# Attention operand staging: block-diagonal q built on GpSimd with a mask, replicated k/q rows loaded by one DMA, and a separate padded v tile per batch element

A Trainium2 kernel in raw Bass, reviewed for correctness before it was run.

## The reference

~~~python
import numpy as np
import jax
import jax.numpy as jnp
def _softmax(x, axis=-1):
    return jax.nn.softmax(x, axis=axis)
def _gelu(x):
    return jax.nn.gelu(x, approximate=True)
def _silu(x):
    return jax.nn.silu(x)
def _sigmoid(x):
    return jax.nn.sigmoid(x)
def _layernorm(x, axis=-1, eps=1e-05):
    m = jnp.mean(x, axis=axis, keepdims=True)
    v = jnp.var(x, axis=axis, keepdims=True)
    return (x - m) / jnp.sqrt(v + eps)
def _scatter_add(tgt, idx, src, axis=0):
    return tgt.at[idx].add(src)
def _segment_sum(src, seg, n):
    return jax.ops.segment_sum(src, seg, n)
kernel_name = 'mk_early_fusion_d1_tok_img512_r4_6033d2'
def setup_inputs(seed: int=0):
    np.random.seed(seed)
    _w = jnp.asarray
    def _rec_inputs():
        import jax
        import jax.numpy as jnp
        _rk = jax.random.key(seed)
        x = -0.000147625 + 0.999875 * jax.random.normal(jax.random.fold_in(_rk, 1), (64, 3, 224, 224), jnp.float32)
        txt = 0.00355565 + 0.408319 * jax.random.normal(jax.random.fold_in(_rk, 2), (64, 128, 128), jnp.float32)
        return (x, txt)
    x, txt = _rec_inputs()
    def _L0_tok_setup():
        import jax, jax.numpy as jnp
        import numpy as np
        N_PATCHES = 8
        PATCH = 28
        C = 3
        IN_D = C * PATCH * PATCH
        HID = 128
        SEQ = N_PATCHES * N_PATCHES + 1
        def _positional_embedding(seq_len, dim):
            i = np.arange(seq_len)[:, None].astype(np.float32)
            j = np.arange(dim)[None, :].astype(np.float32)
            ang = i / np.power(100000.0, j / dim)
            pe = np.where(j % 2 == 0, np.sin(ang), np.cos(ang))
            return jnp.asarray(pe, dtype=jnp.float32)
        key = jax.random.key(seed)
        k1, k2, k3, k4 = jax.random.split(key, 4)
        B = 64
        X = jax.random.normal(k1, (B, C, 224, 224), dtype=jnp.float32)
        bound = 1.0 / np.sqrt(IN_D)
        W = jax.random.uniform(k2, (HID, IN_D), minval=-bound, maxval=bound, dtype=jnp.float32)
        b = jax.random.uniform(k3, (HID,), minval=-bound, maxval=bound, dtype=jnp.float32)
        class_token = jax.random.uniform(k4, (1, HID), dtype=jnp.float32)
        pos_embed = _positional_embedding(SEQ, HID)
        return {'X': X, 'W': W, 'b': b, 'class_token': class_token, 'pos_embed': pos_embed}
    _L0_tok_all = _L0_tok_setup()
    _L0_tok_in = {k: v for k, v in _L0_tok_all.items() if k in ('W', 'b', 'class_token', 'pos_embed')}
    del _L0_tok_all
    def _L0_attn_setup():
        import jax, jax.numpy as jnp
        import numpy as np
        NUM_HEADS = 8
        NUM_GROUPS = 32
        EPS = 0.0001
        def group_norm(x, scale, bias):
            b, l, c = x.shape
            xg = x.reshape(b, l, NUM_GROUPS, c // NUM_GROUPS)
            mean = jnp.mean(xg, axis=(1, 3), keepdims=True)
            var = jnp.var(xg, axis=(1, 3), keepdims=True)
            xg = (xg - mean) * jax.lax.rsqrt(var + EPS)
            return xg.reshape(b, l, c) * scale + bias
        key = jax.random.key(seed)
        ks = jax.random.split(key, 6)
        bs, L, C = (4, 256, 128)
        hf = C // NUM_HEADS
        x = jax.random.normal(ks[0], (bs, L, C), dtype=jnp.float32)
        W_qkv = jax.random.normal(ks[1], (C, C * 2), dtype=jnp.float32) * (1.0 / C)
        gn_qkv_scale = jnp.ones((C * 2,), dtype=jnp.float32)
        gn_qkv_bias = jnp.zeros((C * 2,), dtype=jnp.float32)
        rel_emb = jax.random.normal(ks[2], (hf * 2, 2 * L - 1), dtype=jnp.float32) * (1.0 / hf)
        gn_out_scale = jnp.ones((C,), dtype=jnp.float32)
        gn_out_bias = jnp.zeros((C,), dtype=jnp.float32)
        return {'x': x, 'W_qkv': W_qkv, 'gn_qkv_scale': gn_qkv_scale, 'gn_qkv_bias': gn_qkv_bias, 'rel_emb': rel_emb, 'gn_out_scale': gn_out_scale, 'gn_out_bias': gn_out_bias}
    _L0_attn_all = _L0_attn_setup()
    _L0_attn_in = {k: v for k, v in _L0_attn_all.items() if k in ('W_qkv', 'gn_qkv_scale', 'gn_qkv_bias', 'rel_emb', 'gn_out_scale', 'gn_out_bias')}
    del _L0_attn_all
    def _L0_ffn_setup():
        import jax, jax.numpy as jnp
        import numpy as np
        K = 2
        key = jax.random.key(seed)
        ks = jax.random.split(key, 6)
        B, T, d, E, dff = (2, 512, 128, 8, 512)
        x = jax.random.normal(ks[0], (B, T, d), dtype=jnp.float32)
        Wg = jax.random.normal(ks[1], (d, E), dtype=jnp.float32) * 0.02
        W1 = jax.random.normal(ks[2], (E, d, dff), dtype=jnp.float32) * 0.02
        b1 = jnp.zeros((E, dff), dtype=jnp.float32)
        W2 = jax.random.normal(ks[3], (E, dff, d), dtype=jnp.float32) * 0.02
        b2 = jnp.zeros((E, d), dtype=jnp.float32)
        return {'x': x, 'Wg': Wg, 'W1': W1, 'b1': b1, 'W2': W2, 'b2': b2}
    _L0_ffn_all = _L0_ffn_setup()
    _L0_ffn_in = {k: v for k, v in _L0_ffn_all.items() if k in ('Wg', 'W1', 'b1', 'W2', 'b2')}
    del _L0_ffn_all
    return {'x': x, 'txt': txt, 'L0_tok_W': _L0_tok_in['W'], 'L0_tok_b': _L0_tok_in['b'], 'L0_tok_class_token': _L0_tok_in['class_token'], 'L0_tok_pos_embed': _L0_tok_in['pos_embed'], 'L0_attn_W_qkv': _L0_attn_in['W_qkv'], 'L0_attn_gn_qkv_scale': _L0_attn_in['gn_qkv_scale'], 'L0_attn_gn_qkv_bias': _L0_attn_in['gn_qkv_bias'], 'L0_attn_rel_emb': _L0_attn_in['rel_emb'], 'L0_attn_gn_out_scale': _L0_attn_in['gn_out_scale'], 'L0_attn_gn_out_bias': _L0_attn_in['gn_out_bias'], 'L0_ffn_Wg': _L0_ffn_in['Wg'], 'L0_ffn_W1': _L0_ffn_in['W1'], 'L0_ffn_b1': _L0_ffn_in['b1'], 'L0_ffn_W2': _L0_ffn_in['W2'], 'L0_ffn_b2': _L0_ffn_in['b2']}
def reference(x, txt, L0_tok_W, L0_tok_b, L0_tok_class_token, L0_tok_pos_embed, L0_attn_W_qkv, L0_attn_gn_qkv_scale, L0_attn_gn_qkv_bias, L0_attn_rel_emb, L0_attn_gn_out_scale, L0_attn_gn_out_bias, L0_ffn_Wg, L0_ffn_W1, L0_ffn_b1, L0_ffn_W2, L0_ffn_b2):
    import jax
    import jax.numpy as jnp
    def _L0_tok_ref(X, W, b, class_token, pos_embed):
        import jax, jax.numpy as jnp
        import numpy as np
        N_PATCHES = 8
        PATCH = 28
        C = 3
        IN_D = C * PATCH * PATCH
        HID = 128
        SEQ = N_PATCHES * N_PATCHES + 1
        def _positional_embedding(seq_len, dim):
            i = np.arange(seq_len)[:, None].astype(np.float32)
            j = np.arange(dim)[None, :].astype(np.float32)
            ang = i / np.power(100000.0, j / dim)
            pe = np.where(j % 2 == 0, np.sin(ang), np.cos(ang))
            return jnp.asarray(pe, dtype=jnp.float32)
        B = X.shape[0]
        patches = X.reshape(B, C, N_PATCHES, PATCH, N_PATCHES, PATCH)
        patches = patches.transpose(0, 2, 4, 1, 3, 5).reshape(B, N_PATCHES * N_PATCHES, IN_D)
        tokens = jnp.einsum('bpi,hi->bph', patches, W) + b
        cls = jnp.broadcast_to(class_token[None, :, :], (B, 1, HID))
        tokens = jnp.concatenate([cls, tokens], axis=1)
        return tokens * pos_embed[None, :, :]
    def _L0_attn_ref(x, W_qkv, gn_qkv_scale, gn_qkv_bias, rel_emb, gn_out_scale, gn_out_bias):
        import jax, jax.numpy as jnp
        import numpy as np
        NUM_HEADS = 8
        NUM_GROUPS = 32
        EPS = 0.0001
        def group_norm(x, scale, bias):
            b, l, c = x.shape
            xg = x.reshape(b, l, NUM_GROUPS, c // NUM_GROUPS)
            mean = jnp.mean(xg, axis=(1, 3), keepdims=True)
            var = jnp.var(xg, axis=(1, 3), keepdims=True)
            xg = (xg - mean) * jax.lax.rsqrt(var + EPS)
            return xg.reshape(b, l, c) * scale + bias
        bs, L, C = x.shape
        hf = C // NUM_HEADS
        qkv = x @ W_qkv
        qkv = group_norm(qkv, gn_qkv_scale, gn_qkv_bias)
        qkv = qkv.reshape(bs, L, NUM_HEADS, hf * 2).transpose((0, 2, 3, 1))
        q = qkv[:, :, :hf // 2]
        k = qkv[:, :, hf // 2:hf]
        v = qkv[:, :, hf:]
        rel_idx = jnp.arange(L)[:, None] - jnp.arange(L)[None, :] + (L - 1)
        rpe = rel_emb[:, rel_idx]
        rpe_q = rpe[:hf // 2]
        rpe_k = rpe[hf // 2:hf]
        rpe_v = rpe[hf:]
        logits = jnp.einsum('bhdi,bhdj->bhij', q, k) + jnp.einsum('bhdi,dij->bhij', q, rpe_k) + jnp.einsum('bhdi,dij->bhij', k, rpe_q)
        attn = jax.nn.softmax(logits, axis=3).astype(jnp.float32)
        wv = jnp.einsum('bhij,bhdj->bhdi', attn, v)
        wve = jnp.einsum('bhij,dij->bhdi', attn, rpe_v)
        out = (wv + wve).transpose((0, 3, 1, 2)).reshape(bs, L, C)
        return group_norm(out, gn_out_scale, gn_out_bias)
    def _L0_ffn_ref(x, Wg, W1, b1, W2, b2):
        import jax, jax.numpy as jnp
        import numpy as np
        K = 2
        logits = jnp.einsum('btd,de->bte', x, Wg)
        probs = jax.nn.softmax(logits, axis=-1)
        top_p, _top_i = jax.lax.top_k(probs, K)
        top_p = top_p / jnp.sum(top_p, axis=-1, keepdims=True)
        b2_sum = jnp.sum(b2, axis=0)
        out = jnp.zeros_like(x)
        for i in range(K):
            w_in = x * top_p[..., i:i + 1]
            h = jax.nn.gelu(jnp.einsum('btd,edf->ebtf', w_in, W1) + b1[:, None, None, :], approximate=False)
            out = out + jnp.einsum('ebtf,efd->btd', h, W2) + b2_sum
        return out
    h = _L0_tok_ref(x, L0_tok_W, L0_tok_b, L0_tok_class_token, L0_tok_pos_embed)
    h = jnp.concatenate([h, txt], axis=1)
    h = h + _L0_attn_ref(_layernorm(h, axis=-1), L0_attn_W_qkv, L0_attn_gn_qkv_scale, L0_attn_gn_qkv_bias, L0_attn_rel_emb, L0_attn_gn_out_scale, L0_attn_gn_out_bias)
    h = h + _L0_ffn_ref(_layernorm(h, axis=-1), L0_ffn_Wg, L0_ffn_W1, L0_ffn_b1, L0_ffn_W2, L0_ffn_b2)
    return h
_drawn_inputs = setup_inputs
def setup_inputs(seed=0):
    import zlib
    import numpy as np
    out = dict(_drawn_inputs(seed))
    spreads = {'L0_attn_gn_qkv_scale': (1.0, 0.2),
     'L0_attn_gn_qkv_bias': (0.0, 0.1),
     'L0_attn_gn_out_scale': (1.0, 0.2),
     'L0_attn_gn_out_bias': (0.0, 0.1),
     'L0_ffn_b1': (0.0, 0.1),
     'L0_ffn_b2': (0.0, 0.1)}
    factors = {}
    for name, (base, spread) in spreads.items():
        noise = np.random.default_rng([zlib.crc32(name.encode()), seed]).standard_normal(out[name].shape)
        drawn = base * np.exp(spread * noise) if base else spread * noise
        out[name] = jnp.asarray(drawn.astype(out[name].dtype))
    for name, factor in factors.items():
        out[name] = (out[name] * factor).astype(out[name].dtype)
    return out
~~~

## The kernel before

This version passed the check below.

Parts that the change does not touch are left out, as marked.

~~~python
from contextlib import ExitStack
import concourse.bass as bass
from concourse import mybir
F32 = mybir.dt.float32
F32R = mybir.dt.float32r
BF16 = mybir.dt.bfloat16
ACT = mybir.ActivationFunctionType
ALU = mybir.AluOpType
AX = mybir.AxisListType.X
P = 128
B, C_IN, IMG = 64, 3, 224
NP_, PATCH = 8, 28
NPATCH = NP_ * NP_
ROWS = C_IN * PATCH
TXT = 128
L = 1 + NPATCH + TXT
PAIRS = B // 2
T2 = 2 * L
H, HD, DK = 8, 16, 8
BH = 2 * H
OCT = 25
LP = 8 * OCT
RW = 2 * L - 1
GRP = 4
NG = (OCT + GRP - 1) // GRP
JC = [(0, 128), (128, L - 128)]
E, FF = 8, 512
NF = E * FF // P
RING = 4
LAG = 3
SUM_LAG = 2
GT = [(0, 97), (97, 97), (194, 96), (290, 96)]
GO = [0, 97, L, L + 96]
GW = 97
LN_EPS, GN_EPS = 1e-5, 1e-4
NB0 = 4
NT0 = B // NB0
PARTS0 = 4
CO = {}
_at = 0
for _n, _w in (("ident", P), ("ones", P), ("g8", P), ("g4", P), ("mask_r", 8), ("mask_q", 8), ("place", HD + HD + HD)):
    CO[_n] = (_at, _w)
    _at += _w
NCONST = _at
EARLY = "txt mean1 var1 inv1 bc1 proj gmean gvar gaff".split()
OUTPUT = "w2t ot otr ocopy".split()
SCHEDULE = (
    "c c c c am0 c am1 c am2 c am3 vt0 hkeep log0 log1 log2 log3 log4 log5 log6 log7 log8 "
    "log9 log10 log11 log12 c c tr0 tr1 rel0 tr2 rel1 tr3 rel2 tr4 rel3 tr5 rel4 tr6 rel5 rel6 "
    "c pv0 c vt1 rec0 pv1 c rec1 place0 txt place1 c c omean mean1 c ovar c var1 oaff c inv1 oh2 c bc1 mean2 c c "
    "var2 proj c inv2 c "
    "gmean bc2 c gvar c gate c gaff c gate2 c top c c bcast w2t xin w2t w2t ot a otr a ocopy hres a"
).split()
AHEAD = SCHEDULE.count("a")
assert SCHEDULE.count("c") + AHEAD == NF and SCHEDULE.count("w2t") == LAG and AHEAD <= LAG
FILLS = (OCT + 1) // 2
N_QS, N_AS = 16 * BH, 16 * 8
LOGS = 4
def is_first(t):
    return isinstance(t, int) and t == 0
def resident(nc, ctx):
    sb = lambda n, s: ctx.enter_context(nc.sbuf_tensor(n, s, F32))
    return dict(
        con=sb("con", [P, NCONST]),
        wq_z=sb("wq_z", [P, 192]),
        wk_z=sb("wk_z", [P, 192]),
        wv_s=sb("wv_s", [P, P]),
        vec=sb("vec", [P, 16]),
        pos_s=sb("pos_s", [P, 1 + NPATCH]),
# ... lines 70 to 75 left out
        const_in=ctx.enter_context(nc.semaphore("const_in")))
N_CONST = 16 * (15 + 8)
def patch_embed(nc, a, tok_scratch, R):
    with ExitStack() as ctx:
        sb = lambda n, s, d=F32: ctx.enter_context(nc.sbuf_tensor(n, s, d))
        sem = lambda n: ctx.enter_context(nc.semaphore(n))
# ... lines 82 to 87 left out
        ps = [ctx.enter_context(nc.psum_tensor(f"tok_ps{i}", [P, 512], F32)) for i in range(2)]
# ... lines 89 to 94 left out
        QS = PATCH // PARTS0
        def load(sp, i, slot):
            for b in range(NB0):
                for c in range(C_IN):
                    src = a["x"][bass.ds(i * NB0 + b, 1), c, :, :].rearrange("b (y r) w -> r (b y) w", r=PATCH)
                    dst = xt[c * PATCH:(c + 1) * PATCH, slot, b * NP_ * IMG:(b + 1) * NP_ * IMG]
                    sp.dma_start(dst.rearrange("r (y w) -> r y w", w=IMG), src).then_inc(x_in[slot], 16)
        def store(sp, i, slot):
            sp.wait_ge(tok_copied, i + 3)
# ... lines 104 to 122 left out
        @block.gpsimd
        def _(pool):
            for x in (wt_hi, wt_lo):
                nc.gpsimd.memset(x[64:P, :, :].bitcast(F32), 0.0).then_inc(zeroed, 1)
# ... lines 127 to 141 left out
        @block.scalar
        def _(act):
            vec = R["vec"]
            for dst, src in [(R["con"][:, :], a["consts"]), (R["wq_z"][:, 64:128], a["wq"]), (R["wk_z"][:, 64:128], a["wk"]),
# ... lines 146 to 148 left out
                             (R["b2_s"][:, :], a["b2"]), (R["w2_s"][:, :, :], a["w2"]), (R["rv"][:, :], a["rel_v"])]:
                act.dma_start(dst, src).then_inc(R["const_in"], 16)
            for r in range(8):
                c0 = 126 - r
                act.dma_start(R["rw"][r:P - 7 + r:8, :], a["rel_rev"][:, c0:c0 + RW]).then_inc(R["const_in"], 16)
            act.wait_ge(w_in, 16)
            act.wait_ge(zeroed, 4)
            nc.scalar.activation(wt_hi[0:ROWS, :, :], wt, ACT.Copy).then_inc(w_hi_ready, 1)
            def copy_tokens(k, slot):
                act.wait_ge(part_used, k * (2 * PARTS0) + (slot + 2) * PARTS0)
                act.wait_ge(tok_out[slot], k * 16 + 16)
                nc.scalar.activation(tok[:, slot, :], ps[slot][:, 0:n], ACT.Copy).then_inc(tok_copied, 1)
            def split(k, slot, before_last):
                act.wait_ge(x_in[slot], (k + 1) * (16 * C_IN * NB0))
                for q in range(PARTS0):
                    act.wait_ge(part_used, k * (2 * PARTS0) + slot * PARTS0 + q + 1)
                    if q == PARTS0 - 1:
                        before_last()
                    nc.scalar.activation(xh[0:ROWS, q * QS:(q + 1) * QS, :], part_of(slot, q), ACT.Copy).then_inc(hi_ready, 1)
            split(0, 0, lambda: None)
            split(0, 1, lambda: copy_tokens(0, 0))
# ... lines 170 to 190 left out
def fused_block(nc, txt, w1, tok_scratch, u_scratch, out, R):
    with ExitStack() as ctx:
        sb = lambda n, s, d=F32: ctx.enter_context(nc.sbuf_tensor(n, s, d))
        sem = lambda n: ctx.enter_context(nc.semaphore(n))
        con, wq_z, wk_z, wv_s, vec, pos_s, wg_s, b1_s, b2_s, rv, w2_s, rw = (
            R[n] for n in "con wq_z wk_z wv_s vec pos_s wg_s b1_s b2_s rv w2_s rw".split())
        K = {n: con[:, a:a + w] for n, (a, w) in CO.items()}
# ... lines 198 to 207 left out
        t2 = sb("t2", [P, 2 * LP])
        e1 = sb("e1", [P, 2 * LP])
        e2 = sb("e2", [P, 2 * LP])
        q_f, k_f = sb("q_f", [P, LP]), sb("k_f", [P, LP])
        st, st_o = sb("st", [P, 4, 6]), sb("st_o", [P, 2, 6])
        mv, mv_o = sb("mv", [P, 4, 2]), sb("mv_o", [P, 2, 2])
        gst, gst_o = (sb(n, [P, 7, 4]) for n in ("gst", "gst_o"))
        q_bd = sb("q_bd", [P, OCT, BH, 8])
        a_rep = sb("a_rep", [P, BH, LP])
        a_bd = sb("a_bd", [P, OCT, BH, 8])
        mx = sb("mx", [P, 32])
        lp = sb("lp", [P, OCT, L])
        pr = [sb(f"probs{c}", [P, OCT, BH, 8]) for c in range(2)]
        v_pad = sb("v_pad", [P, 2, H, 32])
        one_pad = sb("one_pad", [P, 2, 32])
        top8 = sb("top8", [P, 4, 8])
        dl = sb("dl", [P, 8])
        wait_slot = sb("wait_slot", [P, 4])
        ep = sb("ep", [P, 8])
        rs1, rs2 = sb("rs1", [P, 4]), sb("rs2", [P, 4])
        rs1_t, ep_t = sb("rs1_t", [4, GW]), sb("ep_t", [8, GW])
        rs2_t = ep_t[0:4, :]
        x_hi = sb("x_hi", [P, T2], F32R)
        x_lo = sb("x_lo", [P, T2], F32R)
        ratio = sb("ratio", [P, T2])
        hres = sb("hres", [P, T2])
        gelu1 = sb("gelu1", [P, RING, T2])
        gelu2 = sb("gelu2", [P, RING, T2])
# ... lines 236 to 238 left out
        bank = [ctx.enter_context(nc.psum_tensor(f"bank{i}", [P, 512], F32)) for i in range(8)]
        zb, yb, lg, pv, misc = bank[0:2], bank[2], bank[3:5], bank[5:7], bank[7]
        lt = bank[3:7]
        LN = {"1": (misc, e1, e2, rs1, rs1_t), "2": (pv[0], t1, t2, rs2, rs2_t)}
# ... lines 243 to 247 left out
        S = {n: sem(n) for n in names}
# ... lines 249 to 252 left out
        GS, GB, OS, OB, BT, CL = vec[:, 0:4], vec[:, 4:8], vec[:, 8:9], vec[:, 9:10], vec[:, 10:11], vec[:, 11:12]
        V2 = lambda t: t[:, 0:T2]
        block = ctx.enter_context(nc.Block())
        def turn(attend, mlp, end, n, late, early):
            f, ahead, w = AHEAD, 0, NF - LAG
            for s in SCHEDULE:
# ... lines 259 to 273 left out
                elif late is not None:
                    attend(s, late)
        def turns(eng, attend, mlp, end, setup=lambda: None):
            for s in EARLY:
                attend(s, 0)
# ... lines 279 to 284 left out
        def ring_wait(eng, sem_, f, n):
            if f >= RING or not is_first(n):
                eng.wait_ge(sem_, n * NF + f - RING + 1)
        @block.sync
        def _(sp):
            def tokens(t, spread_free=lambda: None):
                sp.dma_start(tok[:, :, :], tok_scratch[:, bass.ds(t * 2, 2), :]).then_inc(S["tok_in"], 16)
                spread_free()
                sp.dma_start(txt_s[:, :, :], txt[bass.ds(t * 2, 2), :, :].rearrange("b t c -> t b c")).then_inc(S["tok_in"], 16)
            def spread(t):
                sp.wait_ge(S["norm"], t * 4 + 2)
                for src, x in enumerate((k_f, q_f)):
                    sp.dma_start(u_scratch[:, src, :, :], x[:, :]).then_inc(S["u_out"], 16)
                for bh in range(BH):
                    rows = slice(DK * bh, DK * bh + DK)
                    sp.dma_start(q_bd[rows, :, bh, :], q_f[rows, :].rearrange("p (o r) -> p o r", r=8)).then_inc(S["q_spread"], 16)
                sp.wait_ge(S["u_out"], t * 32 + 32)
                for r in range(8):
                    sp.dma_start(a_rep[r:P - 7 + r:8, :, :], u_scratch[:, :, :, :].rearrange("b s d i -> (s d) b i")).then_inc(S["a_spread"], 16)
            def store(n):
                sp.wait_ge(S["os_ready"], n * 2 + 4)
                for k, (a, w) in enumerate(GT):
                    sp.dma_start(out[bass.ds(n * T2 + a, w), :], o_s[0:w, k, :]).then_inc(S["out_done"], 16)
            tokens(0)
            for piece in range(2):
                sp.dma_start(w1_st[piece].rearrange("d (e f) -> d e f", f=FF),
                             w1[4 * piece:4 * piece + 4, :, :].rearrange("e d f -> d e f")).then_inc(S["w1_in"], 16)
            for t in range(2):
                sp.wait_ge(S["h_ready"], t * 2 + 2)
                tokens(t + 1, lambda: sp.wait_ge(S["log_ready"], t * FILLS) if t else sp.wait_ge(S["setup_pool"], 1))
                spread(t)
            with sp.Fori(0, PAIRS - 3) as n:
                sp.wait_ge(S["h_ready"], n * 2 + 6)
                tokens(n + 3, lambda: sp.wait_ge(S["log_ready"], n * FILLS + 2 * FILLS))
                spread(n + 2)
                store(n)
            sp.wait_ge(S["log_ready"], (PAIRS - 1) * FILLS)
            spread(PAIRS - 1)
            store(PAIRS - 3)
            store(PAIRS - 2)
            store(PAIRS - 1)
            sp.wait_ge(S["out_done"], 64 * PAIRS + 64)
        @block.tensor
        def _(pe):
# ... lines 329 to 356 left out
            def mean_of(k, t):
                pe.wait_ge(S["h_ready" if k == "1" else "h2_ready"], t * 2 + 2)
                src = h[:, :, :].rearrange("p b l -> p (b l)") if k == "1" else h2[:, :]
                mm(LN[k][0][:, 0:T2], ones, src, start=True, stop=True).then_inc(S["mean" + k], 1)
            def var_of(k, t):
                ps, _, sq, _, _ = LN[k]
# ... lines 363 to 365 left out
                m.then_inc(S["var" + k], 1)
            def broadcast(ps, rows, first, src):
                for i, a in enumerate(GO):
                    m = mm(ps[:, a:a + GW], ident[0:rows, first + i:first + i + 1].broadcast_to([rows, P]), src,
                           start=True, stop=True)
                return m
            def transpose_v(b, t):
                if b == 0:
                    pe.wait_ge(S["norm"], t * 4 + 4)
                for c, (j0, jn) in enumerate(JC):
                    i = nc.tensor.transpose(misc[0:jn, c * P:(c + 1) * P], e2[:, b * L + j0:b * L + j0 + jn], ident)
                i.then_inc(S["vt"], 1)
            def attend(s, t):
# ... lines 379 to 389 left out
                elif s in ("inv1", "inv2"):
                    pe.wait_ge(S["rstd" + s[3]], t + 1)
                    ps, _, _, rs, _ = LN[s[3]]
                    nc.tensor.transpose(ps[0:4, 0:GW], rs[0:GW, 0:4], ident[0:GW, 0:GW]).then_inc(S["rstd_tr" + s[3]], 1)
                elif s in ("bc1", "bc2"):
                    pe.wait_ge(S["rstd_row" + s[2]], t + 1)
                    ps, _, _, _, rs_t = LN[s[2]]
                    broadcast(ps, 4, 0, rs_t[:, :]).then_inc(S["rstd_bc" + s[2]], 1)
                elif s == "proj":
# ... lines 399 to 404 left out
                    mm(lg[0][:, 0:T2], wv_s[:, :], V2(e2), start=True, stop=True).then_inc(S["v_ready"], 1)
                elif s == "gmean":
                    pe.wait_ge(S["mv_ready"], t * 4 + 4)
                    mm(lg[1][:, 0:4], g8, mv[:, :, 0], start=True, stop=True).then_inc(S["gmean"], 1)
                elif s == "gvar":
                    pe.wait_ge(S["gspread"], t + 1)
                    mm(lg[1][:, 0:4], g8, gst[:, 3, :], start=True, stop=True).then_inc(S["gvar"], 1)
                elif s == "vt0":
                    transpose_v(0, t)
                elif s[:3] == "log":
                    i = int(s[3:])
                    if i == 0:
                        pe.wait_ge(S["q_spread"], t * N_QS + N_QS)
                        pe.wait_ge(S["a_masked"], t * 4 + 4)
                    elif i >= LOGS:
                        pe.wait_ge(S["log_done"], t * FILLS + i - LOGS + 1)
                    for k in range(2 if 2 * i + 1 < OCT else 1):
                        o = 2 * i + k
                        dst = lt[i % LOGS][:, k * 256:k * 256 + L]
                        mm(dst, q_bd[:, o, :, :], k_f[:, 0:L], start=True, stop=False)
                        m = mm(dst, a_bd[:, o, :, :], rw[:, 192 - 8 * o:192 - 8 * o + L], start=False, stop=True)
                    m.then_inc(S["log_ready"], 1)
                elif s[:2] == "tr":
                    g = int(s[2])
                    octs = range(g * GRP, min(OCT, (g + 1) * GRP))
                    if g == 0:
                        pe.wait_ge(S["log_done"], t * FILLS + FILLS)
                    for c, (j0, jn) in enumerate(JC):
                        if g > 0:
# ... lines 434 to 437 left out
                        m.then_inc(S["tr_ready"], 1)
                elif s == "vt1":
                    pe.wait_ge(S["v_copied"], t * 4 + 2)
                    transpose_v(1, t)
                elif s in ("pv0", "pv1"):
                    b = int(s[2])
                    pe.wait_ge(S["wm_done"], t * NG + NG)
                    pe.wait_ge(S["v_copied"], t * 4 + 2 + 2 * b)
                    for e in range(2):
                        for c, (j0, jn) in enumerate(JC):
                            for z in range(2):
                                for j in range(H // 2):
                                    hh = 2 * j + e
                                    w = v_pad[0:jn, c, hh, :] if z == 0 else one_pad[0:jn, e, :]
                                    m = mm(pv[b][32 * j:32 * j + 32, 256 * z:256 * z + LP], w,
                                           pr[c][0:jn, :, H * b + hh, :], start=(e == 0 and c == 0 and z == 0),
                                           stop=False, skip_group_check=True, tile_position=(0, 32 * j))
                    m.then_inc(S["pv_done"], 1)
                elif s[:3] == "rel":
                    g = int(s[3])
                    for c in range(2):
                        pe.wait_ge(S[f"tr{c}_copied"], t * NG + g + 1)
                    if g >= 2:
                        pe.wait_ge(S["wm_done"], t * NG + g - 1)
                    octs = range(g * GRP, min(OCT, (g + 1) * GRP))
                    for o in octs:
                        part = pv[g % 2][:, (o - octs[0]) * P:(o - octs[0] + 1) * P]
# ... lines 465 to 478 left out
                elif s == "omean":
                    pe.wait_ge(S["omv"], t * 2 + 2)
                    mm(pv[0][:, 0:2], g4, mv_o[:, :, 0], start=True, stop=True).then_inc(S["omean"], 1)
                elif s == "ovar":
                    pe.wait_ge(S["ospread"], t + 1)
                    mm(pv[0][:, 0:2], g4, gst_o[:, 3, 0:2], start=True, stop=True).then_inc(S["ovar"], 1)
                elif s == "gate":
                    pe.wait_ge(S["x2"], t + 1)
# ... lines 487 to 489 left out
                elif s == "top":
                    pe.wait_ge(S["p1_ready"], t + 1)
                    nc.tensor.transpose(pv[0][0:8, 0:GW], ep[0:GW, :], ident[0:GW, 0:GW]).then_inc(S["ep_tr"], 1)
                elif s == "bcast":
                    pe.wait_ge(S["ep_copied"], t + 1)
# ... lines 495 to 497 left out
            pe.wait_ge(S["setup_dve"], 9)
            turns(pe, attend, mlp, end, lambda: pe.wait_ge(S["w1_split"], 2))
        @block.vector
        def _(dve):
# ... lines 502 to 504 left out
            def mlp(f, n):
                dve.wait_ge(S["z_ready"], n * NF + f + 1)
                ring_wait(dve, S["hs_done"], f, n)
                v.tensor_tensor(gelu2[:, f % RING, :], zb[f % 2][:, 0:T2], ratio[:, :], ALU.mult).then_inc(S["z2_done"], 1)
            def end(s, n, _f):
                if s == "ot":
                    dve.wait_ge(S["w2_done"], n * NF + NF)
                    dve.wait_ge(S["hres_done"], n + 1)
                    v.tensor_tensor(hres[:, :], yb[:, 0:T2], hres[:, :], ALU.add).then_inc(S["ot_ready"], 1)
                elif s == "ocopy":
                    dve.wait_ge(S["o_t"], n + 1)
# ... lines 516 to 518 left out
            def layernorm(s, k, t):
                src = h[:, :, :].rearrange("p b l -> p (b l)") if k == "1" else h2[:, :]
                ps, delta, sq, rs, rs_t = LN[k]
                if s == "mean":
                    dve.wait_ge(S["mean" + k], t + 1)
                    v.tensor_tensor(V2(delta), src, ps[:, 0:T2], ALU.subtract).then_inc(S["delta" + k], 1)
                    dve.wait_ge(S["delta" + k], t + 1)
                    v.tensor_tensor(V2(sq), V2(delta), V2(delta), ALU.mult).then_inc(S["square" + k], 1)
                elif s == "var":
                    dve.wait_ge(S["var" + k], t + 1)
                    v.tensor_scalar(rs[0:GW, 0:4], ps[0:GW, 0:4], LN_EPS, None, ALU.add).then_inc(S["vareps" + k], 1)
                elif s == "inv":
                    dve.wait_ge(S["rstd_tr" + k], t + 1)
                    v.tensor_copy(rs_t[:, :], ps[0:4, 0:GW]).then_inc(S["rstd_row" + k], 1)
                else:
                    dve.wait_ge(S["rstd_bc" + k], t + 1)
                    v.tensor_tensor(V2(sq), V2(delta), ps[:, 0:T2], ALU.mult).then_inc(S["x" + k], 1)
            def group_spread(m, stats, gs, psum, ready, tmp, done, t):
                gm, dm, d2, spread = (gs[:, i, 0:m] for i in range(4))
# ... lines 538 to 540 left out
                dve.wait_ge(tmp, t * 2 + 1)
                v.tensor_tensor(d2, dm, dm, ALU.mult).then_inc(tmp, 1)
                dve.wait_ge(tmp, t * 2 + 2)
                v.tensor_tensor(spread, d2, stats[:, 0:m, 1], ALU.add).then_inc(done, 1)
            def group_affine(m, gs, rstd, part, done, scale, bias, t):
                gm, _, d2, _, rs, sc, bi = (gs[:, i, 0:m] for i in range(7))
                dve.wait_ge(rstd, t + 1)
                v.tensor_tensor(sc, scale, rs, ALU.mult).then_inc(part, 1)
                dve.wait_ge(part, t * 2 + 1)
                v.tensor_tensor(d2, gm, sc, ALU.mult).then_inc(part, 1)
                dve.wait_ge(part, t * 2 + 2)
                v.tensor_tensor(bi, bias, d2, ALU.subtract).then_inc(done, 1)
            def reciprocal(b, t):
                dve.wait_ge(S["pv_done"], t * 2 + b + 1)
                v.reciprocal(t2[:, b * LP:b * LP + L], pv[b][:, 256:256 + L]).then_inc(S["rec_done"], 1)
            def attend(s, t):
                if s == "txt":
# ... lines 558 to 560 left out
                    v.scalar_tensor_tensor(out=h[:, :, 1:1 + NPATCH], in0=tok[:, :, :], scalar=BT,
                                           in1=pos_s[:, 1:].unsqueeze(1).broadcast_to([P, 2, NPATCH]),
                                           op0=ALU.add, op1=ALU.mult).then_inc(S["h_ready"], 1)
                    dve.wait_ge(S["txt_t"], t + 1)
                    v.tensor_copy(h[:, :, 1 + NPATCH:], misc[:, 0:2 * P].rearrange("p (b l) -> p b l", b=2)).then_inc(S["h_ready"], 1)
# ... lines 566 to 573 left out
                elif s == "proj":
# ... lines 575 to 582 left out
                    for k in range(4):
                        v.bn_aggr(mv[:, k, :], st[:, k, :]).then_inc(S["mv_ready"], 1)
                elif s == "gmean":
                    group_spread(4, mv, gst, lg[1][:, 0:4], S["gmean"], S["gtmp"], S["gspread"], t)
                elif s == "gvar":
                    dve.wait_ge(S["gvar"], t + 1)
                    v.tensor_scalar(gst[:, 4, :], lg[1][:, 0:4], GN_EPS, None, ALU.add).then_inc(S["gve"], 1)
                elif s == "gaff":
                    group_affine(4, gst, S["grstd"], S["affine_part"], S["affine"], GS, GB, t)
                elif s[:2] == "am":
                    o0, o1 = (0, 7, 13, 19, OCT)[int(s[2]):int(s[2]) + 2]
                    if s == "am0":
                        dve.wait_ge(S["a_spread"], t * N_AS + N_AS)
                    v.tensor_tensor(a_bd[:, o0:o1, :, :],
                                    a_rep[:, :, 8 * o0:8 * o1].rearrange("p b (o r) -> p o b r", r=8),
                                    K["mask_q"].unsqueeze(1).unsqueeze(1).broadcast_to([P, o1 - o0, BH, 8]),
                                    ALU.mult).then_inc(S["a_masked"], 1)
                elif s[:3] == "log":
                    i = int(s[3:])
                    w = 2 if 2 * i + 1 < OCT else 1
                    src = lt[i % LOGS][:, :].rearrange("p (k x) -> p k x", k=2)[:, 0:w, 0:L]
                    dve.wait_ge(S["log_ready"], t * FILLS + i + 1)
                    v.tensor_reduce(mx[:, 2 * i:2 * i + w], src, AX, ALU.max, negate=True).then_inc(S["max_done"], 1)
                elif s[:2] == "tr":
                    g = int(s[2])
                    w = min(OCT, (g + 1) * GRP) - g * GRP
                    dve.wait_ge(S["tr_ready"], t * 2 * NG + 2 * g + 1)
# ... lines 610 to 613 left out
                elif s[:3] == "rel":
# ... lines 615 to 617 left out
                    v.tensor_tensor(wm[:, g * GRP:g * GRP + w, :, :],
                                    pv[g % 2][:, 0:w * P].rearrange("p (o b r) -> p o b r", o=w, r=8),
                                    K["mask_r"].unsqueeze(1).unsqueeze(1).broadcast_to([P, w, BH, 8]),
                                    ALU.mult).then_inc(S["wm_done"], 1)
                elif s in ("place0", "place1"):
                    b = int(s[5])
                    bs = slice(b * LP, b * LP + L)
                    dve.wait_ge(S["pv_ready"], t * 2 + b + 1)
                    dve.wait_ge(S["rec_done"], t * 2 + b + 1)
                    v.tensor_tensor(t1[:, bs], pv[b][:, 0:L], t2[:, bs], ALU.mult).then_inc(S["o_part"], 1)
                    dve.wait_ge(S["o_part"], t * 2 + b + 1)
                    v.bn_stats(st_o[:, b, :], t1[:, bs]).then_inc(S["obn"], 1)
# ... lines 630 to 634 left out
                elif s == "ovar":
                    dve.wait_ge(S["ovar"], t + 1)
                    v.tensor_scalar(gst_o[:, 4, 0:2], pv[0][:, 0:2], GN_EPS, None, ALU.add).then_inc(S["ove"], 1)
                elif s == "oaff":
                    group_affine(2, gst_o, S["orstd"], S["oaff_part"], S["oaffine"],
                                 OS.broadcast_to([P, 2]), OB.broadcast_to([P, 2]), t)
                elif s == "oh2":
                    for b in range(2):
                        dve.wait_ge(S["onorm"], t * 2 + b + 1)
                        bs = slice(b * L, (b + 1) * L)
                        v.tensor_tensor(h2[:, bs], h2[:, bs], t2[:, b * LP:b * LP + L], ALU.add).then_inc(S["h2_ready"], 1)
                elif s == "gate":
                    dve.wait_ge(S["logits"], t + 1)
# ... lines 648 to 652 left out
                elif s == "gate2":
                    dve.wait_ge(S["e_ready"], t + 1)
                    v.tensor_scalar(dl[0:GW, 4:8], ep[0:GW, 0:4], 1.0, None, ALU.add).then_inc(S["e1_ready"], 1)
                    dve.wait_ge(S["e1_ready"], t + 1)
                    v.reciprocal(ep[0:GW, 4:8], dl[0:GW, 4:8]).then_inc(S["p1_ready"], 1)
# ... lines 658 to 660 left out
                elif s == "bcast":
                    dve.wait_ge(S["bcast_ready"], t + 1)
                    v.tensor_tensor(V2(t1), V2(t2), pv[1][:, 0:T2], ALU.mult).then_inc(S["xp_done"], 1)
                elif s == "xin":
                    if not is_first(t):
                        dve.wait_ge(S["z2_done"], t * NF)
                    v.tensor_copy(ratio[:, :], pv[0][:, 0:T2]).then_inc(S["ffn_in"], 1)
                    dve.wait_ge(S["xh_done"], t + 1)
                    v.tensor_tensor(x_lo[:, :], V2(t1), x_hi[:, :].bitcast(F32), ALU.subtract).then_inc(S["ffn_in"], 1)
                elif s == "hres":
                    if not is_first(t):
                        dve.wait_ge(S["o_t"], t)
                    v.tensor_scalar(hres[:, :], h2[:, :], b2x2[:, :], None, ALU.add).then_inc(S["hres_done"], 1)
            z = S["setup_dve"]
            v.memset(wq_z[:, 0:64], 0.0); v.memset(wq_z[:, 128:192], 0.0)
            v.memset(wk_z[:, 0:64], 0.0); v.memset(wk_z[:, 128:192], 0.0)
            v.memset(q_f[:, :], 0.0); v.memset(k_f[:, :], 0.0).then_inc(z, 2)
            v.memset(half[:, 0:1], -0.5).then_inc(z, 1)
            v.memset(half[:, 1:2], 2.718281828459045).then_inc(z, 1)
            v.memset(v_pad[:, :, :, :], 0.0).then_inc(z, 1)
            dve.wait_ge(z, 5)
            v.memset(one_pad[:, :, :], 0.0).then_inc(z, 1)
            dve.wait_ge(z, 6)
            for e in range(2):
                last = v.memset(one_pad[:, e, HD * e:HD * e + HD], 1.0)
            last.then_inc(z, 1)
            dve.wait_ge(S["const_in"], N_CONST)
            for b in range(2):
                v.tensor_tensor(h[:, b, 0:1], CL, pos_s[:, 0:1], ALU.mult)
            v.tensor_reduce(b2x2[:, :], b2_s[:, :], AX, ALU.add).then_inc(z, 1)
            dve.wait_ge(z, 8)
            v.tensor_scalar(b2x2[:, :], b2x2[:, :], 2.0, None, ALU.mult).then_inc(z, 1)
            dve.sem_inc(S["out_done"], 64)
            dve.sem_inc(S["os_ready"], 2)
# ... lines 695 to 698 left out
                    v.tensor_tensor(w1_lo[:, a], w1_st[piece], w1_hi[:, a].bitcast(F32), ALU.subtract).then_inc(S["w1_split"], 1)
            turns(dve, attend, mlp, end, split_w1)
        @block.scalar
        def _(act):
            a = nc.scalar.activation
            def mlp(f, n):
                act.wait_ge(S["z2_done"], n * NF + f + 1)
                ring_wait(act, S["w2_done"], f, n)
                a(gelu1[:, f % RING, :], zb[f % 2][:, 0:T2], ACT.Gelu, bias=b1_s[:, f:f + 1]).then_inc(S["g_done"], 1)
                a(gelu2[:, f % RING, :], gelu2[:, f % RING, :], ACT.Gelu, bias=b1_s[:, f:f + 1]).then_inc(S["g_done"], 1)
            def copy_v(b, t):
                act.wait_ge(S["vt"], t * 2 + b + 1)
                if b == 1:
                    act.wait_ge(S["pv_done"], t * 2 + 1)
                for c, (j0, jn) in enumerate(JC):
                    blk = v_pad[0:jn, c, :, :].rearrange("p h n -> p (h n)")
                    dst = bass.AP(tensor=blk.tensor, offset=blk.offset, ap=[list(blk.ap[0]), [64, H // 2], [32 + HD, 2], [1, HD]])
                    a(dst, misc[0:jn, c * P:(c + 1) * P].rearrange("p (j e d) -> p j e d", j=H // 2, e=2),
                      ACT.Copy).then_inc(S["v_copied"], 1)
            def attend(s, t):
                if s == "gaff":
                    act.wait_ge(S["affine"], t + 1)
                    sc, bi = gst[:, 5, :], gst[:, 6, :]
                    for k, dst in enumerate((q_f, k_f)):
                        a(dst[:, 0:L], misc[:, 256 * k:256 * k + L], ACT.Identity,
                          bias=bi[:, k:k + 1], scale=sc[:, k:k + 1]).then_inc(S["norm"], 1)
                    for b in range(2):
                        a(e2[:, b * L:(b + 1) * L], lg[0][:, b * L:(b + 1) * L], ACT.Identity,
                          bias=bi[:, 2 + b:3 + b], scale=sc[:, 2 + b:3 + b]).then_inc(S["norm"], 1)
                elif s == "vt0":
                    copy_v(0, t)
                elif s == "hkeep":
                    if not is_first(t):
                        act.wait_ge(S["hres_done"], t)
                    a(h2[:, :], h[:, :, :].rearrange("p b l -> p (b l)"), ACT.Copy).then_inc(S["h_kept"], 1)
                elif s[:3] == "log":
                    i = int(s[3:])
                    w = 2 if 2 * i + 1 < OCT else 1
                    if i == 0 and not is_first(t):
                        act.wait_ge(S["pv_ready"], t * 2)
                    act.wait_ge(S["max_done"], t * FILLS + i + 1)
                    for k in range(w):
                        o = 2 * i + k
                        m = a(lp[:, o, 0:L], lt[i % LOGS][:, k * 256:k * 256 + L], ACT.Exp, bias=mx[:, o:o + 1])
                    m.then_inc(S["log_done"], 1)
                elif s[:2] == "tr":
                    g, jn = int(s[2]), JC[1][1]
                    w = min(OCT, (g + 1) * GRP) - g * GRP
                    act.wait_ge(S["tr_ready"], t * 2 * NG + 2 * g + 2)
                    a(pr[1][0:jn, g * GRP:g * GRP + w, :, :].rearrange("p o b r -> p (o b r)"),
                      lg[1][0:jn, 0:w * P], ACT.Copy).then_inc(S["tr1_copied"], 1)
                elif s == "vt1":
                    copy_v(1, t)
                elif s == "oaff":
                    act.wait_ge(S["oaffine"], t + 1)
                    for b in range(2):
                        bs = slice(b * LP, b * LP + L)
                        a(t2[:, bs], t1[:, bs], ACT.Identity, bias=gst_o[:, 6, b:b + 1], scale=gst_o[:, 5, b:b + 1]).then_inc(S["onorm"], 1)
                elif s == "xin":
                    act.wait_ge(S["xp_done"], t + 1)
                    a(x_hi[:, :], V2(t1), ACT.Copy).then_inc(S["xh_done"], 1)
            act.wait_ge(S["setup_dve"], 7)
            act.wait_ge(S["const_in"], N_CONST)
            act.wait_ge(S["w1_in"], 32)
            for piece in range(2):
                a(w1_hi[:, 2048 * piece:2048 * piece + 2048], w1_st[piece], ACT.Copy).then_inc(S["w1_hi_ready"], 1)
            turns(act, attend, mlp, lambda s, n, f: None)
        @block.gpsimd
        def _(pool):
            g = nc.gpsimd
            def gelu_sum(f, n):
                pool.wait_ge(S["g_done"], n * (2 * NF) + 2 * f + 2)
                g.tensor_tensor(gelu1[:, f % RING, :], gelu1[:, f % RING, :], gelu2[:, f % RING, :], ALU.add).then_inc(S["hs_done"], 1)
            def mlp(f, n):
# ... lines 773 to 775 left out
                if s == "w2t" and f >= NF - SUM_LAG:
                    gelu_sum(f, n)
            def rsqrt(x, ready, done, t):
                pool.wait_ge(ready, t + 1)
                g.tensor_tensor(x, x, half[0:x.shape[0], 0:1].broadcast_to(list(x.shape)), ALU.pow).then_inc(done, 1)
            def attend(s, t):
                if s in ("var1", "var2"):
                    rsqrt(LN[s[3]][3][0:GW, 0:4], S["vareps" + s[3]], S["rstd" + s[3]], t)
                elif s == "gvar":
                    rsqrt(gst[:, 4, :], S["gve"], S["grstd"], t)
                elif s == "ovar":
                    rsqrt(gst_o[:, 4, 0:2], S["ove"], S["orstd"], t)
                elif s == "gate":
                    pool.wait_ge(S["dl_ready"], t + 1)
                    g.tensor_tensor(ep[0:GW, 0:4], half[0:GW, 1:2].broadcast_to([GW, 4]), dl[0:GW, 0:4], ALU.pow).then_inc(S["e_ready"], 1)
            g.memset(q_bd[:, :, :, :], 0.0).then_inc(S["setup_pool"], 1)
            pool.wait_ge(S["setup_dve"], 7)
            pool.wait_ge(S["const_in"], N_CONST)
            turns(pool, attend, mlp, end)
def build(nc, a, out):
    tok_scratch = nc.dram_tensor("tok_scratch", (P, B, NPATCH), F32, kind="Internal").ap()
    u_scratch = nc.dram_tensor("u_scratch", (BH, 2, DK, LP), F32, kind="Internal").ap()
    with ExitStack() as ctx:
        R = resident(nc, ctx)
        patch_embed(nc, a, tok_scratch, R)
        fused_block(nc, a["txt"], a["w1"], tok_scratch, u_scratch, out.rearrange("b l c -> (b l) c"), R)
def shape_constants(np):
    c = np.zeros((P, NCONST), np.float32)
    p = np.arange(P)
    def put(name, value):
        a, w = CO[name]
        c[:, a:a + w] = value
    put("ident", np.eye(P))
    put("ones", 1.0 / P)
    put("g8", (p[:, None] // 8 == p[None] // 8) / 8.0)
    put("g4", (p[:, None] // 4 == p[None] // 4) / 4.0)
    put("mask_r", p[:, None] // HD == np.arange(8)[None])
    put("mask_q", p[:, None] % 8 == np.arange(8)[None])
    w = np.zeros((P, 3 * HD))
    w[:, HD:2 * HD] = p[:, None] % HD == np.arange(HD)[None]
    put("place", w)
    return c
def kernel(**inputs):
    import numpy as np
    import concourse.bacc as bacc
    from concourse.bass_utils import run_bass_kernel_spmd
    i = {k: np.asarray(v) for k, v in inputs.items()}
    qkv = i["L0_attn_W_qkv"].reshape(P, H, 2 * HD)
    parts = (slice(0, DK), slice(DK, 2 * DK), slice(2 * DK, 2 * HD))
    def gn_columns(v):
# ... lines 826 to 843 left out
    aps = {k[3:]: nc.dram_tensor(k, v.shape, mybir.dt.from_np(v.dtype), kind="ExternalInput").ap() for k, v in arrays.items()}
    out = nc.dram_tensor("out", (B, L, P), F32, kind="ExternalOutput").ap()
# ... lines 846 to 848 left out
~~~

## The change

The change removes most of the small DMAs from the attention prologue. The block-diagonal `q_bd` is now built on GpSimd as `q_f` times a constant `mask_bh`, in five octet slices `qs0` to `qs4` spread over the software-pipelined schedule. The eight strided loads of `a_rep` become one broadcast DMA from a re-laid `u_scratch`. `v_pad` gets one buffer per batch element, so the second V transpose can run directly after the first instead of waiting for `pv0`.

~~~diff
--- before.py
+++ after.py
@@ -37,25 +37,25 @@
 NT0 = B // NB0
 PARTS0 = 4
 CO = {}
 _at = 0
-for _n, _w in (("ident", P), ("ones", P), ("g8", P), ("g4", P), ("mask_r", 8), ("mask_q", 8), ("place", HD + HD + HD)):
+for _n, _w in (("ident", P), ("ones", P), ("g8", P), ("g4", P), ("mask_bh", BH), ("mask_r", 8), ("mask_q", 8), ("place", HD + HD + HD)):
     CO[_n] = (_at, _w)
     _at += _w
 NCONST = _at
 EARLY = "txt mean1 var1 inv1 bc1 proj gmean gvar gaff".split()
 OUTPUT = "w2t ot otr ocopy".split()
 SCHEDULE = (
-    "c c c c am0 c am1 c am2 c am3 vt0 hkeep log0 log1 log2 log3 log4 log5 log6 log7 log8 "
+    "c qs3 c qs4 c c am0 c am1 c am2 c am3 vt0 vt1 hkeep log0 log1 log2 log3 log4 log5 log6 log7 log8 "
     "log9 log10 log11 log12 c c tr0 tr1 rel0 tr2 rel1 tr3 rel2 tr4 rel3 tr5 rel4 tr6 rel5 rel6 "
-    "c pv0 c vt1 rec0 pv1 c rec1 place0 txt place1 c c omean mean1 c ovar c var1 oaff c inv1 oh2 c bc1 mean2 c c "
+    "c pv0 c rec0 pv1 c rec1 place0 txt place1 c c omean mean1 c ovar c var1 oaff c inv1 oh2 c bc1 mean2 c c "
     "var2 proj c inv2 c "
-    "gmean bc2 c gvar c gate c gaff c gate2 c top c c bcast w2t xin w2t w2t ot a otr a ocopy hres a"
+    "gmean bc2 c gvar c gate c gaff c gate2 c top c c bcast w2t xin w2t w2t ot a otr qs0 a ocopy qs1 hres a qs2"
 ).split()
 AHEAD = SCHEDULE.count("a")
 assert SCHEDULE.count("c") + AHEAD == NF and SCHEDULE.count("w2t") == LAG and AHEAD <= LAG
 FILLS = (OCT + 1) // 2
-N_QS, N_AS = 16 * BH, 16 * 8
+QS = (0, 5, 10, 15, 20, OCT)
 LOGS = 4
 def is_first(t):
     return isinstance(t, int) and t == 0
 def resident(nc, ctx):
@@ -217,9 +217,9 @@
         a_bd = sb("a_bd", [P, OCT, BH, 8])
         mx = sb("mx", [P, 32])
         lp = sb("lp", [P, OCT, L])
         pr = [sb(f"probs{c}", [P, OCT, BH, 8]) for c in range(2)]
-        v_pad = sb("v_pad", [P, 2, H, 32])
+        v_pad = [sb(f"v_pad{b}", [P, 2, H, 32]) for b in range(2)]
         one_pad = sb("one_pad", [P, 2, 32])
         top8 = sb("top8", [P, 4, 8])
         dl = sb("dl", [P, 8])
         wait_slot = sb("wait_slot", [P, 4])
@@ -293,15 +293,12 @@
                 sp.dma_start(txt_s[:, :, :], txt[bass.ds(t * 2, 2), :, :].rearrange("b t c -> t b c")).then_inc(S["tok_in"], 16)
             def spread(t):
                 sp.wait_ge(S["norm"], t * 4 + 2)
                 for src, x in enumerate((k_f, q_f)):
-                    sp.dma_start(u_scratch[:, src, :, :], x[:, :]).then_inc(S["u_out"], 16)
-                for bh in range(BH):
-                    rows = slice(DK * bh, DK * bh + DK)
-                    sp.dma_start(q_bd[rows, :, bh, :], q_f[rows, :].rearrange("p (o r) -> p o r", r=8)).then_inc(S["q_spread"], 16)
+                    sp.dma_start(u_scratch[src, :, :, :].rearrange("d b i -> b d i"), x[:, :]).then_inc(S["u_out"], 16)
                 sp.wait_ge(S["u_out"], t * 32 + 32)
-                for r in range(8):
-                    sp.dma_start(a_rep[r:P - 7 + r:8, :, :], u_scratch[:, :, :, :].rearrange("b s d i -> (s d) b i")).then_inc(S["a_spread"], 16)
+                sp.dma_start(a_rep[:, :, :], u_scratch[:, :, :, :].rearrange("s d b i -> (s d) (b i)").unsqueeze(1)
+                             .broadcast_to([2 * DK, 8, BH * LP])).then_inc(S["a_spread"], 16)
             def store(n):
                 sp.wait_ge(S["os_ready"], n * 2 + 4)
                 for k, (a, w) in enumerate(GT):
                     sp.dma_start(out[bass.ds(n * T2 + a, w), :], o_s[0:w, k, :]).then_inc(S["out_done"], 16)
@@ -310,9 +307,9 @@
                 sp.dma_start(w1_st[piece].rearrange("d (e f) -> d e f", f=FF),
                              w1[4 * piece:4 * piece + 4, :, :].rearrange("e d f -> d e f")).then_inc(S["w1_in"], 16)
             for t in range(2):
                 sp.wait_ge(S["h_ready"], t * 2 + 2)
-                tokens(t + 1, lambda: sp.wait_ge(S["log_ready"], t * FILLS) if t else sp.wait_ge(S["setup_pool"], 1))
+                tokens(t + 1, lambda: sp.wait_ge(S["log_ready"], t * FILLS) if t else None)
                 spread(t)
             with sp.Fori(0, PAIRS - 3) as n:
                 sp.wait_ge(S["h_ready"], n * 2 + 6)
                 tokens(n + 3, lambda: sp.wait_ge(S["log_ready"], n * FILLS + 2 * FILLS))
@@ -413,9 +410,9 @@
                     transpose_v(0, t)
                 elif s[:3] == "log":
                     i = int(s[3:])
                     if i == 0:
-                        pe.wait_ge(S["q_spread"], t * N_QS + N_QS)
+                        pe.wait_ge(S["q_spread"], t * (len(QS) - 1) + len(QS) - 1)
                         pe.wait_ge(S["a_masked"], t * 4 + 4)
                     elif i >= LOGS:
                         pe.wait_ge(S["log_done"], t * FILLS + i - LOGS + 1)
                     for k in range(2 if 2 * i + 1 < OCT else 1):
@@ -447,9 +444,9 @@
                         for c, (j0, jn) in enumerate(JC):
                             for z in range(2):
                                 for j in range(H // 2):
                                     hh = 2 * j + e
-                                    w = v_pad[0:jn, c, hh, :] if z == 0 else one_pad[0:jn, e, :]
+                                    w = v_pad[b][0:jn, c, hh, :] if z == 0 else one_pad[0:jn, e, :]
                                     m = mm(pv[b][32 * j:32 * j + 32, 256 * z:256 * z + LP], w,
                                            pr[c][0:jn, :, H * b + hh, :], start=(e == 0 and c == 0 and z == 0),
                                            stop=False, skip_group_check=True, tile_position=(0, 32 * j))
                     m.then_inc(S["pv_done"], 1)
@@ -591,9 +588,9 @@
                     group_affine(4, gst, S["grstd"], S["affine_part"], S["affine"], GS, GB, t)
                 elif s[:2] == "am":
                     o0, o1 = (0, 7, 13, 19, OCT)[int(s[2]):int(s[2]) + 2]
                     if s == "am0":
-                        dve.wait_ge(S["a_spread"], t * N_AS + N_AS)
+                        dve.wait_ge(S["a_spread"], t * 16 + 16)
                     v.tensor_tensor(a_bd[:, o0:o1, :, :],
                                     a_rep[:, :, 8 * o0:8 * o1].rearrange("p b (o r) -> p o b r", r=8),
                                     K["mask_q"].unsqueeze(1).unsqueeze(1).broadcast_to([P, o1 - o0, BH, 8]),
                                     ALU.mult).then_inc(S["a_masked"], 1)
@@ -676,9 +673,9 @@
             v.memset(wk_z[:, 0:64], 0.0); v.memset(wk_z[:, 128:192], 0.0)
             v.memset(q_f[:, :], 0.0); v.memset(k_f[:, :], 0.0).then_inc(z, 2)
             v.memset(half[:, 0:1], -0.5).then_inc(z, 1)
             v.memset(half[:, 1:2], 2.718281828459045).then_inc(z, 1)
-            v.memset(v_pad[:, :, :, :], 0.0).then_inc(z, 1)
+            v.memset(v_pad[0][:, :, :, :], 0.0); v.memset(v_pad[1][:, :, :, :], 0.0).then_inc(z, 1)
             dve.wait_ge(z, 5)
             v.memset(one_pad[:, :, :], 0.0).then_inc(z, 1)
             dve.wait_ge(z, 6)
             for e in range(2):
@@ -707,12 +704,12 @@
                 a(gelu1[:, f % RING, :], zb[f % 2][:, 0:T2], ACT.Gelu, bias=b1_s[:, f:f + 1]).then_inc(S["g_done"], 1)
                 a(gelu2[:, f % RING, :], gelu2[:, f % RING, :], ACT.Gelu, bias=b1_s[:, f:f + 1]).then_inc(S["g_done"], 1)
             def copy_v(b, t):
                 act.wait_ge(S["vt"], t * 2 + b + 1)
-                if b == 1:
-                    act.wait_ge(S["pv_done"], t * 2 + 1)
+                if not is_first(t):
+                    act.wait_ge(S["pv_done"], t * 2 - 1 + b)
                 for c, (j0, jn) in enumerate(JC):
-                    blk = v_pad[0:jn, c, :, :].rearrange("p h n -> p (h n)")
+                    blk = v_pad[b][0:jn, c, :, :].rearrange("p h n -> p (h n)")
                     dst = bass.AP(tensor=blk.tensor, offset=blk.offset, ap=[list(blk.ap[0]), [64, H // 2], [32 + HD, 2], [1, HD]])
                     a(dst, misc[0:jn, c * P:(c + 1) * P].rearrange("p (j e d) -> p j e d", j=H // 2, e=2),
                       ACT.Copy).then_inc(S["v_copied"], 1)
             def attend(s, t):
@@ -784,18 +781,26 @@
                 elif s == "gvar":
                     rsqrt(gst[:, 4, :], S["gve"], S["grstd"], t)
                 elif s == "ovar":
                     rsqrt(gst_o[:, 4, 0:2], S["ove"], S["orstd"], t)
+                elif s[:2] == "qs":
+                    o0, o1 = QS[int(s[2]):int(s[2]) + 2]
+                    if s == "qs0":
+                        pool.wait_ge(S["norm"], t * 4 + 2)
+                        if not is_first(t):
+                            pool.wait_ge(S["log_ready"], t * FILLS)
+                    g.tensor_tensor(q_bd[:, o0:o1, :, :],
+                                    q_f[:, 8 * o0:8 * o1].rearrange("p (o r) -> p o r", r=8).unsqueeze(2).broadcast_to([P, o1 - o0, BH, 8]),
+                                    K["mask_bh"].unsqueeze(1).unsqueeze(3).broadcast_to([P, o1 - o0, BH, 8]), ALU.mult).then_inc(S["q_spread"], 1)
                 elif s == "gate":
                     pool.wait_ge(S["dl_ready"], t + 1)
                     g.tensor_tensor(ep[0:GW, 0:4], half[0:GW, 1:2].broadcast_to([GW, 4]), dl[0:GW, 0:4], ALU.pow).then_inc(S["e_ready"], 1)
-            g.memset(q_bd[:, :, :, :], 0.0).then_inc(S["setup_pool"], 1)
             pool.wait_ge(S["setup_dve"], 7)
             pool.wait_ge(S["const_in"], N_CONST)
             turns(pool, attend, mlp, end)
 def build(nc, a, out):
     tok_scratch = nc.dram_tensor("tok_scratch", (P, B, NPATCH), F32, kind="Internal").ap()
-    u_scratch = nc.dram_tensor("u_scratch", (BH, 2, DK, LP), F32, kind="Internal").ap()
+    u_scratch = nc.dram_tensor("u_scratch", (2, DK, BH, LP), F32, kind="Internal").ap()
     with ExitStack() as ctx:
         R = resident(nc, ctx)
         patch_embed(nc, a, tok_scratch, R)
         fused_block(nc, a["txt"], a["w1"], tok_scratch, u_scratch, out.rearrange("b l c -> (b l) c"), R)
@@ -808,8 +813,9 @@
     put("ident", np.eye(P))
     put("ones", 1.0 / P)
     put("g8", (p[:, None] // 8 == p[None] // 8) / 8.0)
     put("g4", (p[:, None] // 4 == p[None] // 4) / 4.0)
+    put("mask_bh", p[:, None] // DK == np.arange(BH)[None])
     put("mask_r", p[:, None] // HD == np.arange(8)[None])
     put("mask_q", p[:, None] % 8 == np.arange(8)[None])
     w = np.zeros((P, 3 * HD))
     w[:, HD:2 * HD] = p[:, None] % HD == np.arange(HD)[None]
~~~

## The check

The check is the build for the chip, then a run in the instruction-level simulator with its race detector on. The run must end, and the outputs must be finite and agree with the reference within bounds. The ways it can end:

A. it passes
B. a data race: two accesses to the same memory (SBUF, PSUM or DRAM) that nothing orders, a PSUM bank conflict among them
C. a semaphore race: a wait that different increments can meet, or an increment or clear that is not ordered with a wait and can change what the wait sees
D. deadlock or hang: instructions wait on each other for ever, whether the build finds the cycle, the simulator stops, or the run times out
E. NaN or inf turns up in an output or on the way
F. wrong values: finite, but they differ from the reference by more than the check allows
G. a read of memory that was never written or still holds another tile's data, or an access out of bounds
H. the build refuses the kernel: no space, an operand or instruction that the hardware rules do not allow, or a check of the builder such as low-precision accumulation
I. the chip stops the program with an error

## The review, before the run

**Riskiest area: which pair each `qs` step serves, and what orders it.**

`qs0` carries the guards for all five slices: `pool.wait_ge(S["norm"], t * 4 + 2)` and, after the first pair, `log_ready >= t * FILLS`. `qs1` to `qs4` wait on nothing and rely on running after `qs0` of the same pair in Pool order. The schedule puts `qs0 qs1 qs2` at the end of a turn and `qs3 qs4` at the start of the next. The first three must therefore be called with the pair whose `gaff` ran in that turn, which is the early pair.

`EARLY` still reads `txt mean1 var1 inv1 bc1 proj gmean gvar gaff`, with no `qs` in it. The prologue is `for s in EARLY: attend(s, 0)`, so it never issues `qs0(0)`. The visible fall-through in `turn` is `elif late is not None: attend(s, late)`. The dispatch lines above it are not shown, but the diff does not touch them, and no branch there can make up for the prologue.

Pool's stream for pair 0:
- `var1(0)` and `gvar(0)`, the latter ending with the increment of `grstd`.
- The first turn's `qs3(0)` at once, reading `q_f[:, 120:160]`, then `qs4(0)` reading `q_f[:, 160:200]`. Neither has a wait.

ACT's `gaff(0)` writes `q_f[:, 0:193]` after `affine >= 1`. DVE raises `affine` three small ops after `grstd`. ACT's write is therefore ordered after Pool's `pow`, but not after `qs3`. Nothing orders `qs3` after ACT's write either, because only `qs0` waits on `norm`.

Each slice covers 5*16*8 = 640 elements per partition. At the roughly 2.6 cycles per element that the Trainium skill's "GPSIMD Engine Reference" gives for two-input ops, that is about 1.4 µs. The read therefore very likely overlaps the write in time as well. This is an unordered read and write of SBUF. There is no uninitialised read, since `q_f` was cleared and Pool waited for `setup_dve >= 7`.

**The same omission stalls the run later.** PE's `log0(0)` waits for `q_spread >= 5`, and Pool has raised it only to 2. Pool reaches `qs0(0)` only after `ovar(0)`, whose `ove` needs DVE past the logits that PE has not produced. That is a cycle. The unordered `q_f` access comes first in time, so a detector that stops at the access reports it. A detector that reports only at the end would show the hang instead.

**Checked and found safe**
- `mask_bh` is `p // 8 == bh`. The product gives the same `q_bd` layout as the old row-block DMAs, zeros included, so dropping the memset is sound. Columns 193 to 199 of `q_f` stay zero.
- The operands are three free dimensions of 5, 16 and 8, like the existing `am` multiply. GpSimd touches SBUF only.
- `u_scratch` is now (2, 8, 16, 200), and `(s d) (b i)` is contiguous. Broadcasting by 8 gives partition `sd*8 + r`, the same rows as `a_rep[r:P - 7 + r:8]`. Repeating a DMA source is legal.
- `a_spread` is one DMA of 16 per pair against `t * 16 + 16`. `u_out` stays at 32 per pair.
- `a_rep` and `u_scratch` reuse: `log_ready >= t * FILLS` before `spread(t)` implies the earlier pair's `a_masked`, hence its `a_spread`.
- `v_pad[b]` reuse: `pv_done >= 2t - 1 + b` is exactly the previous pair's reader of that buffer.
- `misc` between `vt0` and `vt1`: PE waits for `v_copied >= 4t + 2`. `pv1` waits for `4t + 4` before the next `txt`.
- `setup_dve` still sums to 5 at the first wait, with one increment for both `v_pad` clears.
- The number of `c` steps is unchanged, so the MLP count assertion holds.
- SBUF grows by about 2 KiB for `v_pad` and 64 B for `con`. The visible tiles leave room for that.
- Numerics: multiplying by 0 or 1 in fp32 is exact.

**Least trusted place:** `qs3` and `qs4` at the head of the first turn, with `EARLY` lacking `qs0 qs1 qs2`.

Chances: A 3%, B 58%, C 2%, D 32%, E 0.5%, F 1%, G 1%, H 2%, I 0.5%.

Forecast: B

## The result

The version failed with a data race.

~~~text
RaceCondition: Single-core race (core 0)
WRITE(q_f) without proper synchronization with prior op READ(q_f) which is Pool instruction #10, but this WRITE is only synchronized with Pool instructions through #9.
Prior Instruction I-4435 :  PL TensorTensor out=[dt.float32@q_bd_set+1920:[[3200, 128], [1, 640]]] in=[dt.float32@q_f_set+120:[[200, 128], [8, 5], [0, 16], [1, 8]], dt.float32@con_set+512:[[592, 128], [0, 5], [1, 16], [0, 8]]] op=AluOpType.mult  update:S[q_spread]++1
Current Instruction I-3687 : ACT Activation wait:S[affine]>=1 out=[dt.float32@q_f_set:[[200, 128], [1, 193]]] in=[dt.float32@bank7_set:[[512, 128], [1, 193]], dt.float32@gst_set+24:[[28, 128], [1, 1]], dt.float32@gst_set+20:[[28, 128], [1, 1]], 0] func=ActivationFunctionType.Identity  update:S[norm]++1
~~~

## The repair

A later version passed the same check. Against the failing version:

~~~diff
--- before.py
+++ after.py
@@ -36,19 +36,19 @@
 NB0 = 4
 NT0 = B // NB0
 PARTS0 = 4
 CO = {}
 _at = 0
 for _n, _w in (("ident", P), ("ones", P), ("g8", P), ("g4", P), ("mask_bh", BH), ("mask_r", 8), ("mask_q", 8), ("place", HD + HD + HD)):
     CO[_n] = (_at, _w)
     _at += _w
 NCONST = _at
-EARLY = "txt mean1 var1 inv1 bc1 proj gmean gvar gaff".split()
+EARLY = "txt mean1 var1 inv1 bc1 proj gmean gvar gaff qs0 qs1 qs2".split()
 OUTPUT = "w2t ot otr ocopy".split()
 SCHEDULE = (
     "c qs3 c qs4 c c am0 c am1 c am2 c am3 vt0 vt1 hkeep log0 log1 log2 log3 log4 log5 log6 log7 log8 "
     "log9 log10 log11 log12 c c tr0 tr1 rel0 tr2 rel1 tr3 rel2 tr4 rel3 tr5 rel4 tr6 rel5 rel6 "
     "c pv0 c rec0 pv1 c rec1 place0 txt place1 c c omean mean1 c ovar c var1 oaff c inv1 oh2 c bc1 mean2 c c "
     "var2 proj c inv2 c "
     "gmean bc2 c gvar c gate c gaff c gate2 c top c c bcast w2t xin w2t w2t ot a otr qs0 a ocopy qs1 hres a qs2"
 ).split()
 AHEAD = SCHEDULE.count("a")
~~~

## Why

**The fault.** The change splits the building of `q_bd` into five Pool steps. Only the first one waits for its input: under `if s == "qs0":` stands `pool.wait_ge(S["norm"], t * 4 + 2)`. The steps `qs1` to `qs4` have no wait and rely on coming after `qs0` of the same pair in Pool's order.

The schedule places `qs0 qs1 qs2` at the end of a turn and `qs3 qs4` at the head of the next. The first pair has no turn before it, only the prologue `for s in EARLY: attend(s, 0)`. In the failing version `EARLY` ends at `gaff`, so the prologue issues no `qs` step.

**Order of events.** For pair 0 Pool runs the powers for `var1` and `gvar`, the second of which raises `grstd`. Its next visible work is `qs3` at the head of the first turn. Meanwhile DVE waits for `grstd`, does the three operations of `group_affine` and raises `affine`. ACT then writes `q_f[:, 0:193]`.

The message shows these two operations:
- The Pool read starts at `q_f_set+120` and the output at `q_bd_set+1920`. These are 8*15 and 15*128, so the step is `qs3`, with octets 15 to 19 and columns 120 to 159.
- The ACT write waits for `affine` at 1, so it is `gaff` with t = 0. It covers columns 0 to 192, which contain the whole read.

The chain from Pool through `grstd` and `affine` to ACT ends at the last power. "Only synchronized with Pool instructions through #9" fits that power as #9 and `qs3` as #10. Earlier Pool code is partly left out, so the numbers cannot be counted from the start. Program meaning needs the write before the read. No semaphore orders them either way, and the run had the read first.

**The repair.** The only changed line appends `qs0 qs1 qs2` to `EARLY`. In the prologue Pool now reaches `qs0` of pair 0 after `gaff` and waits for `norm` at 2. ACT gives that count after writing both `q_f` and `k_f`. `qs3` and `qs4` follow on Pool, so their reads come after the write.

The reverse hazard, the next pair's `gaff` overwriting `q_f`, is closed too. PE waits at `log0` for all five `q_spread` increments before it reaches the `proj` and `gmean` that lead to the next `affine`. This cures the fault and does not merely silence the check, since the wait is for the event that produces the data.

`EARLY` probably has a second role in `turn`, choosing which steps run for the early pair instead of falling to `elif late is not None:`. The end-of-turn `qs0 qs1 qs2` need the early pair. The passing run fits that reading, but the dispatch lines are left out.

**Not settled.** Without the race report the failing version should also stall (not run). In code order PE's `log0` of pair 0 waits for `q_spread` at 5. Pool has given 2 by `qs3` and `qs4`, and the next `qs0` lies behind `ovar`. Pool's `ovar` waits for `ove`, which DVE gives only after PE work that follows `log0`.

## On a chip

It would do harm by the code: `qs3` can read `q_f` before ACT writes it, so part of `q_bd` could be built from the cleared zeros, and the semaphore counts then point to a stall at `log0`. The Trainium skill's "Trainium Architecture — The Big Picture" says engines run in parallel and synchronise only through semaphores, so nothing on the chip would supply the missing order. No chip run is shown.

## The review in hindsight

The review was right in both cause and letter. The deciding step was to expand the prologue instead of the steady turn: "with no `qs` in it. The prologue is `for s in EARLY: attend(s, 0)`, so it never issues `qs0(0)`." From there it wrote out Pool's stream for pair 0 and named `qs3` reading `q_f[:, 120:160]` against ACT's `gaff` write, the very pair in the message. It also predicted that the write is ordered after Pool's power but not after `qs3`, which is what "through #9" fits.

It saw the later stall as well, and chose between the two by asking which comes first in time. The estimate of 1.4 µs was not needed for the verdict: a missing order is enough, and the message lists the read simply as the prior operation.

## What to carry to other kernels

When a pipelined schedule gains steps that cross the turn boundary, write out each engine's stream for the first trip, prologue included, and check that every new step appears there. If several steps rely on a wait in the first of them, make sure that first step runs before the others on every trip, not only in the steady state. A step list that is kept apart from the schedule must be checked whenever the schedule changes.
